# A change to a kernel

A Trainium2 kernel in raw Bass. Each change is traced through the code before it is run; then its result is given, and at the end why.

## The inputs

The reference program's inputs, by name, type and shape:

~~~text
x: float32 [8, 256, 256]
ctx_512: float32 [8, 64, 64]
L0_attn_weight: float32 [2, 256]
L0_attn_bias: float32 [256]
L0_attn_decay_value: float32 [2, 1]
L0_xattn_Wq: float32 [256, 256]
L0_xattn_Wkv_expand: float32 [512, 64]
L0_xattn_Wout: float32 [256, 256]
L0_ffn_router_w: float32 [256, 8]
L0_ffn_gate_w: float32 [8, 256, 256]
L0_ffn_up_w: float32 [8, 256, 256]
L0_ffn_down_w: float32 [8, 256, 256]
L0_ffn_shared_gate_w: float32 [256, 256]
L0_ffn_shared_up_w: float32 [256, 256]
L0_ffn_shared_down_w: float32 [256, 256]
L1_attn_W_q: float32 [256, 256]
L1_attn_W_kv: float32 [256, 256]
L1_attn_W_o: float32 [256, 256]
L1_xattn_Wq: float32 [2048, 256]
L1_xattn_w_kc_q: float32 [16, 128, 192]
L1_xattn_w_kc_kv: float32 [16, 128, 64]
L1_xattn_W_qr: float32 [16, 192, 64]
L1_xattn_W_kr: float32 [16, 64, 64]
L1_xattn_Wo: float32 [256, 2048]
L1_ffn_w_gate_up: float32 [2048, 256]
L1_ffn_w_proj: float32 [256, 1024]
~~~

## The kernel

This version passes the check below. Parts that the changes do not touch are left out, as marked.

~~~python
import concourse.bass as bass
from concourse import mybir
from contextlib import ExitStack
import numpy as np
F32, F16, BF16, I32 = mybir.dt.float32, mybir.dt.float16, mybir.dt.bfloat16, mybir.dt.int32
ALU = mybir.AluOpType
ACT = mybir.ActivationFunctionType
AX = mybir.AxisListType
P = 128
NB, S, D = 8, 256, 256
T = S // P
C = D // P
L, DC = 64, 64
NH = 16
HD = D // NH
NP = NH // 2
NE = 8
KQ, DCQ, R = 128, 192, 64
FH = 1024
GRP = 64
# ... lines 21 to 26 stand in the diff
HEADS = 2
NPREP = 8
# ... lines 29 to 35 left out
def constants():
# ... lines 37 to 78 left out
    back = np.stack([np.cos(w), -np.sin(w)], 1) / HD
    back[:, 1, 0] = alt / HD
    for name, a in (("dft", fwd), ("dft_back", back)):
        full = np.zeros((NH, HD, NH, 2, 8))
        for q in range(NH):
            full[q, :, q, :, :] = a
# ... lines 85 to 91 stand in the diff
    def __init__(self, q, own):
        self.q, self.own, self.steps, self.passed = q, own, 0, {}
    def wait_ge(self, sem, value):
        if self.passed.get(sem.num, 0) < value:
            self.q.wait_ge(sem, value)
            self.passed[sem.num] = value
# ... lines 98 to 101 left out
class Plan:
# ... lines 103 to 109 stand in the diff
    EDGE = {"PE": 20, "ACT": 8, "DVE": 8, "POOL": 10, "SP": 0, "AIR": 0}
    def __init__(self):
        self.parts = {}
    def add(self, name, u, g, engine, length, after=(), rank=0.0, banks=0, until=None):
        self.parts[(name, u, g)] = (engine, length, [k for k in after if k], rank, banks, until)
    def settle(self, n_banks, passes):
        then = {k: [] for k in self.parts}
        for k, (_, _, after, _, _, _) in self.parts.items():
# ... lines 118 to 155 left out
        for k, (e, _, after, _, _, _) in self.parts.items():
# ... lines 157 to 212 left out
def lay_plan():
    p = Plan()
    every = range(NB)
    def chain(name, u, g, after, rank, pe=48, hi=60, lo=68, lo_on="DVE"):
# ... lines 217 to 255 left out
    last_of = {"e": "ed_lo", "h": "ho_lo", "f": "fw_c"}
    for n, (kind, i) in enumerate(turns):
# ... lines 258 to 269 stand in the diff
            before = [("ho_lo", 0, i - 1)] if i else []
            p.add("hk", 0, i, "PE", 25, [("in_h", 0, i), ("in_mix", 0, 0)] + before, rank, 1, ("hk_c", 0, i))
# ... lines 272 to 283 left out
        else:
# ... lines 285 to 289 left out
            for n2 in range(4):
                p.add("f_q", 0, 4 * i + n2, "POOL", 164, [("f_q", 0, 4 * i + n2 - 1) if n2 else ("f_gt", 0, i)], rank)
            p.add("fw", 0, i, "PE", 40, [("f_q", 0, 4 * i + 3), ("in_const", 0, 0)], rank, 1, ("fw_c", 0, i))
# ... lines 293 to 305 stand in the diff
        p.add("ctx_lo", u, 0, "DVE", 28, [("ctx_hi", u, 0)], k)
# ... lines 307 to 345 left out
        before = [("rk_seen", u - 1, 0)] if u else []
        p.add("rk_seen", u, 0, "DVE", 45, [("rt_hot", u, 0)] + before, k - 0.5)
        p.add("rk", u, 0, "PE", 20, [("rt_hot", u, 0)] + before, k - 0.5, 1, ("rk_slot", u, 0))
# ... lines 349 to 355 stand in the diff
            p.add("sh_h", u, m, "DVE", 88, [("sh_t", u, m)], late)
        p.add("hs_hi", u, 0, "ACT", 63, [("sh_h", u, 1)], late)
        p.add("hs_lo", u, 0, "POOL", 120, [("hs_hi", u, 0)], late)
        p.add("proj", u, 2, "PE", 136, [("hs_lo", u, 0), ("ps_lo", 0, 2)], late, 1, ("res", u, 2))
# ... lines 360 to 369 stand in the diff
        k = 10 + 0.1 * n
        o = n - ELANES if n >= ELANES else None
        gate = [("tb_tile", 0, 0), ("in_zero", 0, 0)] + [("in_sent", u, 0) for u in every]
        if n < LANES:
            gate += prepared
        p.add("x_ld", n, 0, "SP", 160, gate + ([("x_in_st", o, 0)] if o is not None else []), k)
        p.add("x_in", n, 0, "AIR", 250, [("x_ld", n, 0)])
        chain("x_t", n, 0, [("x_in", n, 0)], k, pe=28, hi=38, lo=42)
        p.add("x_gu", n, 0, "PE", 137, [("x_t_lo", n, 0)] + [("ed_lo", 0, e) for e in range(NE)], k, 1, ("x_h", n, 0))
# ... lines 379 to 385 left out
    for u in range(NB, 2 * NB):
        i = u - NB
        o = u - LANES if i >= LANES else None
# ... lines 389 to 395 stand in the diff
        p.add("in", u, 0, "AIR", 250, [("ld", u, 0)])
        p.add("ld_ctx", u, 0, "SP", 90, gate + [old("rope")], k)
# ... lines 398 to 462 left out
def build(nc, A, K, out):
    ctx = ExitStack()
    with ctx:
        program(nc, A, K, out, ctx)
def program(nc, A, K, out, ctx):
    plan = lay_plan()
    sems = {}
    def sem(name):
        if name not in sems:
            sems[name] = ctx.enter_context(nc.semaphore(name))
# ... lines 473 to 475 left out
    def done(name, u, g=0):
        return says(name), plan.place[(name, u, g)]
    def sb(name, shape, dt=F32):
        return ctx.enter_context(nc.sbuf_tensor(name, shape, dt))
    class Area:
        def __init__(self, name, size):
            self.t, self.at, self.size = sb(name, [P, size // 4], F32), 0, size
        def tile(self, shape, dt=F32, rows=P):
            n = int(np.prod(shape)) * (4 if dt in (F32, I32) else 2)
            n4 = -(-n // 4)
            a = self.t[0:rows, self.at // 4:self.at // 4 + n4]
            self.at += -(-n4 * 4 // 32) * 32
            assert self.at <= self.size, (self.at, self.size)
            if dt != F32:
                a = a.bitcast(dt)
            if len(shape) > 1:
                names = "abcd"[:len(shape)]
                a = a.rearrange("p (" + " ".join(names) + ") -> p " + " ".join(names), **dict(zip(names, shape)))
            return a
        def pair(self, shape, dt=F16, rows=P):
            return self.tile(shape, dt, rows), self.tile(shape, dt, rows)
        def back(self, at=0):
            self.at = at
            return self
    k = Box()
    k.nc, k.A, k.K, k.out, k.plan, k.says, k.done = nc, A, K, out, plan, says, done
    late = ("dft", "dft_back", "decay_steps", "decay_mask", "tile_no", "expert_no", "region_edges", "no_rows")
# ... lines 503 to 506 left out
    k.first = ("identity", "all_ones")
    k.late = late
# ... lines 509 to 523 left out
    k.one = sb("one", [P, 1])[:]
# ... lines 525 to 535 stand in the diff
    k.w_o0 = wide.pair([C, D])
    k.w_router = wide.pair([C, NE])
    stage_at = wide.at
    k.W = []
    for n in range(2):
        W = Box()
        at = wide.at
        stage = wide.tile([1536])
# ... lines 544 to 578 left out
    pre.raw_o1 = wide.tile([C, D])
# ... lines 580 to 604 stand in the diff
        B.hf = B.y.rearrange("p t n -> p (t n)")
        B.rden = a.tile([8, 2])
        B.sg = B.ph[0].bitcast(F32)
        B.xs = B.pf.rearrange("p (t n) -> p t n", t=T)
        B.hot = a.tile([T, NE], F16)
        B.cnt = a.tile([NE], F16)
        B.slot = a.tile([T], I32)
# ... lines 612 to 620 stand in the diff
    tab.edge, tab.hot, tab.pick = a.tile([NW, NE + 1]), a.tile([NW, NE]), a.tile([NW, NE])
    tab.cnt, tab.nt, tab.ones8, tab.ends = (a.tile([NE]) for n in range(4))
    tab.cnt_i = a.tile([NE], I32)
    tab.begin, tab.last_at, tab.late_by = (a.tile([NE]) for n in range(3))
    tab.ex, tab.first, tab.mine, tab.cap = (a.tile([NT]) for n in range(4))
    tab.r_base, tab.r_last, tab.r_late = (a.tile([NW]) for n in range(3))
# ... lines 627 to 633 stand in the diff
        k.X.append(X)
    assert wide.at <= EARLY
    for n in range(LANES):
        if n < 2:
# ... lines 638 to 644 stand in the diff
            for a_ in pool_:
                if a_.at + -(-size // 32) * 32 <= a_.size:
                    return a_.tile(shape, dt, rows)
            raise AssertionError("no room")
        area = tile([4608])
        def part(at, words, dt=F32):
# ... lines 651 to 653 left out
        B.x, B.y, B.got = (tile([T, D]) for m in range(3))
        B.xT = (tile([C, S], F16), tile([C, S], F16))
        B.ss = tile([2 * S])
        B.ctx, B.kv, B.rot = (tile([DC]) for m in range(3))
        B.kv2 = tile([P])
        B.kvd = (tile([P + 2], F16), tile([P], F16))
        B.kvT = (tile([P], F16), tile([P], F16))
        B.n2, B.rs, B.rt = (tile([T, 2 * NH]) for m in range(3))
        B.mx = tile([T, NH])
        B.mT = tile([S], BF16)
        B.rden = tile([2, T, 2])
        B.inv = tile([T])
        B.stats, B.mv = tile([T, 6]), tile([T, 2])
        B.rstd, B.mean, B.shift = (tile([T]) for m in range(3))
        B.qc, B.kn = (part(512 * m, 512).rearrange(tn, t=T) for m in (1, 2))
        B.qk = part(512, 1024).rearrange("p (a t n) -> p a t n", a=2, t=T)
        B.sq = part(1536, 1024).rearrange(tn, t=T)
        B.direct, B.cross = B.sq[:, 0, :].rearrange(tn, t=T), B.sq[:, 1, :].rearrange(tn, t=T)
        B.kns = tuple(part(2560 + 256 * m, 256, F16).rearrange(tn, t=T) for m in range(2))
        B.vT = tuple(part(3072 + 256 * m, 256, F16).rearrange(tn, t=C) for m in range(2))
        B.oT = B.qT = tuple(part(1024 * m, 1024, F16).rearrange("p (g n) -> p g n", g=NP // 2) for m in range(2))
        B.hT = tuple(part(1024 * m, 1024, F16).rearrange("p (m n) -> p m n", n=S) for m in range(2))
        B.ph, B.pl = ([part(2048 + 256 * (2 * m + r), 256, F16) for r in range(2)] for m in range(2))
        B.pf = part(3072, 512)
        B.of = part(3584, 512).rearrange("p (n t e) -> p n t e", n=2, t=T)
# ... lines 679 to 685 stand in the diff
        return psum[plan.banks[(name, u, g)][n]]
    k.bank = bank
    k.sent = nc.dram_tensor("sent_rows", (NE * REGION, D), F32).ap()
# ... lines 689 to 695 stand in the diff
        k.stage_no[turn] = n
# ... lines 697 to 703 left out
def lands(k, kind, i):
    n = k.stage_no[kind, i]
# ... lines 706 to 712 stand in the diff
    def rows(a):
        return a.rearrange("(c p) n -> p c n", p=P)
    def load(out, in_, s):
        nc.sync.dma_start(out, in_).then_inc(s, 16)
# ... lines 717 to 739 left out
    def ld_spec(u, g):
# ... lines 741 to 743 left out
        load(pre.raw_o1, rows(A["L1_attn_W_o"]), dma["spec"])
        load(pre.dftb, K["dft_back"][0], dma["spec"])
# ... lines 746 to 752 stand in the diff
        n = k.stage_no[kind, i] - 2
        if n >= 0:
            before, at = TURNS[n]
            sp.wait_ge(*done({"e": "ed_lo", "h": "ho_lo", "f": "fw_c"}[before], 0, at))
# ... lines 757 to 779 left out
    def unit_rows(a, u):
        return a[u:u + 1, :, :].rearrange("a (t p) n -> p (a t) n", p=P)
# ... lines 782 to 825 stand in the diff
        load(X.x, k.sent[bass.ds(row, P), :], dma["row"][n % ELANES])
    def x_st(n, g):
        sp.wait_ge(*done("x_out", n))
        load(k.made[n * P:(n + 1) * P, :], k.X[n % ELANES].x, dma["made"][n % ELANES])
    def st(u, g):
        sp.wait_ge(*done("ln_x", u, 3))
# ... lines 832 to 836 left out
    for n in range(LANES):
        sp.wait_ge(dma["lane_out"][n], 16 * NB // LANES)
# ... lines 839 to 845 left out
def tensor_program(k, pe):
    nc, kc, dma, done, says, lane = k.nc, k.kc, k.dma, k.done, k.says, k.lane
    pre, mm = k.pre, nc.tensor.matmul
    def bank(name, u, g=0, n=0):
        before = k.plan.room[(name, u, g)][n]
# ... lines 851 to 904 left out
    def hk(u, j):
        pe.wait_ge(dma["mix"], 16 * 9)
        pe.wait_ge(*lands(k, "h", j))
        if j:
            pe.wait_ge(*done("ho_lo", 0, j - 1))
        W = k.W[k.stage_no["h", j] % 2]
        flip(bank("hk", 0, j), [(n * DC, R, W.kr[:, n, :]) for n in range(HEADS)]).then_inc(says("hk"), 1)
# ... lines 912 to 951 left out
    def turn(u, n):
# ... lines 953 to 965 stand in the diff
        pe.wait_ge(*done("ctx_lo", u))
# ... lines 967 to 971 left out
    def proj(u, n):
        B = lane(u)
# ... lines 974 to 1005 left out
        last.then_inc(says("proj"), 1)
    def q(u, g):
        B = lane(u)
# ... lines 1009 to 1016 left out
        else:
            pe.wait_ge(*done("turn_lo", u, 1))
            pe.wait_ge(*done("ho_lo", 0, NPREP - 1))
# ... lines 1020 to 1025 left out
    def max(u, g):
        B = lane(u)
# ... lines 1028 to 1040 left out
        else:
            t, half = g // 2, g % 2
# ... lines 1043 to 1055 left out
        B = lane(u)
# ... lines 1057 to 1077 left out
    def pv(u, g):
        B, r = lane(u), g % 2
# ... lines 1080 to 1104 left out
        B = lane(u)
# ... lines 1106 to 1113 left out
    def rt(u, g):
        B = lane(u)
# ... lines 1116 to 1122 left out
    def rk(u, g):
        B = lane(u)
# ... lines 1125 to 1137 left out
    def sh(u, m):
        B = lane(u)
# ... lines 1140 to 1146 left out
    def tb(u, g):
# ... lines 1148 to 1155 left out
            pe.wait_ge(*done("tb_tile", 0))
# ... lines 1157 to 1183 left out
        B = lane(u)
# ... lines 1185 to 1195 left out
        B = lane(u)
# ... lines 1197 to 1209 left out
        B = lane(u)
# ... lines 1211 to 1213 left out
        for half in range(2):
# ... lines 1215 to 1223 left out
        B = lane(u)
# ... lines 1225 to 1235 left out
def scalar_program(k, act):
    nc, kc, dma, done, says, lane, bank = k.nc, k.kc, k.dma, k.done, k.says, k.lane, k.bank
# ... lines 1238 to 1254 left out
    def ps_hi(u, n):
        act.wait_ge(dma["shared"], 16 * 4)
# ... lines 1257 to 1279 left out
    def ed_hi(u, e):
# ... lines 1281 to 1283 left out
        fn(k.w_ed[0][:, e, :], W.ed.rearrange("p c n -> p (c n)"), ACT.Copy).then_inc(says("ed_hi"), 1)
    def hk_c(u, j):
        act.wait_ge(*done("hk", 0, j))
        fn(k.krT, bank("hk", 0, j)[0:R, 0:HEADS * DC], ACT.Copy).then_inc(says("hk_c"), 1)
# ... lines 1288 to 1298 left out
    def hq_hi(u, j):
        act.wait_ge(*done("hc", 0, j))
        at = j * HEADS * DC
        fn(k.w_lq[0][:, :, at:at + HEADS * DC], bank("hc", 0, j)[:, 0:D].rearrange(cn, c=C), ACT.Copy).then_inc(says("hq_hi"), 1)
    def ho_hi(u, j):
        act.wait_ge(*done("hq_lo", 0, j))
# ... lines 1305 to 1314 left out
    def ln_x(u, n):
        B = lane(u)
        act.wait_ge(*done("ln_pow", u, n))
        if u >= NB + LANES and n == 0:
            act.wait_ge(dma["lane_out"][u % LANES], 16)
# ... lines 1320 to 1324 left out
        last.then_inc(says("ln_x"), 1)
# ... lines 1326 to 1344 stand in the diff
        act.wait_ge(*done("kv_klo", u))
# ... lines 1346 to 1350 left out
    def q_hi(u, g):
# ... lines 1352 to 1359 stand in the diff
    def mt_c(u, g):
        act.wait_ge(*done("mt", u))
        fn(lane(u).mT[0:NH, :], bank("mt", u)[0:NH, 0:S], ACT.Copy).then_inc(says("mt_c"), 1)
    def scores(u, g):
        return bank("sc", u, g) if u >= NB else bank("sc", u, 0, g)
    def ex_h(u, g):
        act.wait_ge(*done("sc", u, g if u >= NB else 0))
        if g > 1:
            act.wait_ge(*done("pv", u, g - 2))
        fn(lane(u).ph[g % 2], scores(u, g)[:, :], ACT.Exp, scale=0.25 if u < NB else 1.0).then_inc(says("ex_h"), 1)
    def ex_f(u, g):
# ... lines 1371 to 1378 stand in the diff
        act.wait_ge(*done("ot", u, g))
# ... lines 1380 to 1383 left out
    def rt_gate(u, g):
        B = lane(u)
        act.wait_ge(*done("rt_top", u))
        fn(B.score, B.top, ACT.Tanh, scale=0.5).then_inc(says("rt_gate"), 1)
    def sh_t(u, m):
        act.wait_ge(*done("sh", u, m))
        if m:
            act.wait_ge(*done("sh_h", u, m - 1))
        fn(lane(u).sg, bank("sh", u, m)[:, 0:S], ACT.Tanh, scale=0.5).then_inc(says("sh_t"), 1)
    def hs_hi(u, g):
        B = lane(u)
        act.wait_ge(*done("sh_h", u, 1))
        fn(B.oT[0], B.hf.rearrange(cn, c=C), ACT.Copy).then_inc(says("hs_hi"), 1)
    def x_t_hi(n, g):
        act.wait_ge(*done("x_t", n))
        fn(k.X[n % ELANES].xT[0], bank("x_t", n)[:, 0:D], ACT.Copy).then_inc(says("x_t_hi"), 1)
    def x_tan(n, g):
        act.wait_ge(*done("x_gu", n))
        fn(k.X[n % ELANES].tmp, bank("x_gu", n)[:, 0:D], ACT.Tanh, scale=0.5).then_inc(says("x_tan"), 1)
    def x_b_hi(n, g):
        act.wait_ge(*done("x_b", n))
        fn(k.X[n % ELANES].hT[0], bank("x_b", n)[:, 0:D], ACT.Copy).then_inc(says("x_b_hi"), 1)
    def x_out(n, g):
        act.wait_ge(*done("x_dn", n))
        fn(k.X[n % ELANES].x, bank("x_dn", n)[:, 0:D], ACT.Copy, scale=0.5).then_inc(says("x_out"), 1)
    def kd_hi(u, g):
        B = lane(u)
        act.wait_ge(*done("rope", u))
        if u >= NB + LANES:
            act.wait_ge(*done("pv", u - LANES, 3))
# ... lines 1414 to 1426 left out
        B = lane(u)
# ... lines 1428 to 1432 left out
    def gu_t(u, g):
        act.wait_ge(says("gu"), 2 * k.plan.place[("gu", u, g)] - 1)
        if g:
            act.wait_ge(*done("hf", u, g - 1))
        fn(lane(u).sg, bank("gu", u, g, 0)[:, :], ACT.Tanh, scale=0.5).then_inc(says("gu_t"), 1)
    def hf_hi(u, g):
        B = lane(u)
        act.wait_ge(*done("hf", u, g))
        fn(B.hT[0][:, 2 * g:2 * g + 2, :].rearrange("p m n -> p (m n)"), B.hf, ACT.Copy).then_inc(says("hf_hi"), 1)
    def sq(u, g):
        B = lane(u)
        act.wait_ge(*done("hf", u, g))
# ... lines 1445 to 1448 left out
        fn(B.s1 if g else B.ss, B.hf, ACT.Square).then_inc(says("sq"), 1)
# ... lines 1450 to 1454 left out
def vector_program(k, dve):
    nc, kc, dma, done, says, lane, bank = k.nc, k.kc, k.dma, k.done, k.says, k.lane, k.bank
# ... lines 1457 to 1508 left out
    def eg_lo(u, e):
        dve.wait_ge(*done("eg_hi", 0, e))
# ... lines 1511 to 1516 stand in the diff
        hi, lo = cut(k.w_lq, ALL, ALL, slice(j * HEADS * DC, (j + 1) * HEADS * DC))
        rest(lo, bank("hc", 0, j)[:, 0:D].rearrange(cn, c=C), hi).then_inc(says("hq_lo"), 1)
    def ho_lo(u, j):
        dve.wait_ge(*done("ho_hi", 0, j))
        rest(k.w_lo[1][:, j, :], bank("hc", 0, j)[:, D:2 * D], k.w_lo[0][:, j, :]).then_inc(says("ho_lo"), 1)
    def groups(ap):
        return ap.rearrange("p (g n) -> p g n", n=GRP)
    def f_sc(u, i):
        W = k.W[k.stage_no["f", i] % 2]
        dve.wait_ge(*done("f_16", 0, i))
        dve.step(V.tensor_reduce(W.sc32, groups(W.w16), AX.X, ALU.add, apply_absolute_value=True))
        dve.step(V.tensor_scalar(W.sc16, W.sc32, 1.0 / GRP, None, ALU.mult))
        dve.step(V.tensor_scalar(W.sc16, W.sc16, 1e-8, None, ALU.max))
        V.tensor_scalar(W.sc32, W.sc16, 257.0 / 512.0, None, ALU.mult).then_inc(says("f_sc"), 1)
    def f_gt(u, i):
        W, ng = k.W[k.stage_no["f", i] % 2], FW // GRP
        th_b = W.sc32.unsqueeze(2).broadcast_to([P, ng, GRP])
        dve.wait_ge(*done("f_sc", 0, i))
        V.scalar_tensor_tensor(groups(W.qa), groups(W.w16), 1.0, th_b, ALU.mult, ALU.is_gt)
        V.scalar_tensor_tensor(groups(W.qb), groups(W.w16), -1.0, th_b, ALU.mult, ALU.is_gt).then_inc(says("f_gt"), 1)
    def ln(u, n):
        B = lane(u)
        dve.wait_ge(*done("res", u, n))
# ... lines 1540 to 1548 left out
        B = lane(u)
        dve.wait_ge(*done("turn_hi", u, n))
        rest(B.xT[1], bank("turn", u, n)[:, :].rearrange(cn, c=C), B.xT[0]).then_inc(says("turn_lo"), 1)
    def ctx_lo(u, g):
        B = lane(u)
        dve.wait_ge(*done("ctx_hi", u))
        rest(B.ctxT[1], bank("ctx", u)[0:DC, 0:P], B.ctxT[0]).then_inc(says("ctx_lo"), 1)
    def kv_klo(u, g):
        B = lane(u)
        dve.wait_ge(*done("kv_khi", u))
        rest(B.kT[1], bank("kv", u)[:, 0:C * L], B.kT[0]).then_inc(says("kv_klo"), 1)
    def kv_vlo(u, g):
        B = lane(u)
# ... lines 1562 to 1568 left out
    def res(u, n):
        B = lane(u)
        tn = "p (t n) -> p t n"
        if u < NB:
            dve.wait_ge(*done("proj", u, n))
# ... lines 1574 to 1576 left out
                last = V.scalar_tensor_tensor(B.y, ps, 1.0, B.y, ALU.mult, ALU.add)
# ... lines 1578 to 1584 stand in the diff
            dve.wait_ge(*done("proj", u, n))
            last = V.scalar_tensor_tensor(B.y, bank("proj", u, n)[:, :].rearrange(tn, t=T), 1.0, B.x, ALU.mult, ALU.add)
        else:
            dve.wait_ge(*done("rm_pow", u))
            dve.step(V.tensor_scalar(B.inv, B.inv, 0.5, None, ALU.mult))
            dve.wait_ge(*done("proj", u, n))
            for t in range(T):
                last = V.scalar_tensor_tensor(B.y[:, t, :], bank("proj", u, n)[:, t * D:(t + 1) * D], B.inv[:, t:t + 1], B.x[:, t, :], ALU.mult, ALU.add)
        last.then_inc(says("res"), 1)
    def q_lo(u, g):
        B, b = lane(u), bank("q", u, g)
# ... lines 1596 to 1599 left out
            rest(B.qT[1][:, g, :], b[:, :], B.qT[0][:, g, :]).then_inc(says("q_lo"), 1)
# ... lines 1601 to 1608 stand in the diff
            o, b = lane(u).mx[:, g // 2, g % 2 * 8:g % 2 * 8 + 8], bank("max", u, g)[:, :].rearrange("p (h k) -> p h k", k=L)
        V.tensor_reduce(o, b, AX.X, ALU.max).then_inc(says("max_v"), 1)
    def of(u, g):
        B = lane(u)
        if u < NB:
            dve.wait_ge(*done("pv", u, 2 * g + 1))
# ... lines 1615 to 1621 left out
        else:
            dve.wait_ge(*done("pv", u, g))
# ... lines 1624 to 1634 left out
        B, b = lane(u), bank("ot", u, g)
# ... lines 1636 to 1640 left out
    wide = [P, T, NE]
    def rt_top(u, g):
        B = lane(u)
        dve.wait_ge(*done("rt", u))
        dve.step(V.tensor_copy(B.lg, bank("rt", u)[:, 0:T * NE].rearrange("p (t e) -> p t e", t=T)))
        V.tensor_reduce(B.top, B.lg, AX.X, ALU.max).then_inc(says("rt_top"), 1)
# ... lines 1647 to 1654 stand in the diff
        dve.step(V.tensor_reduce(B.first, B.lg, AX.X, ALU.min))
        V.tensor_tensor(B.hot, kc["expert_m8"], B.first.unsqueeze(2).broadcast_to(wide), ALU.is_equal).then_inc(says("rt_hot"), 1)
    def rt_xs(u, g):
        B = lane(u)
        dve.wait_ge(*done("rt_gate", u))
        dve.step(V.tensor_scalar(B.score, B.score, 0.5, 0.5, ALU.mult, ALU.add))
        V.tensor_tensor(B.xs, B.x, B.score.unsqueeze(2).broadcast_to([P, T, D]), ALU.mult).then_inc(says("rt_xs"), 1)
    def rk_seen(u, g):
        B = lane(u)
        dve.wait_ge(*done("rt_hot", u))
        if u:
            dve.wait_ge(*done("rk_seen", u - 1))
# ... lines 1667 to 1669 left out
        V.tensor_tensor(k.seen[u + 1], B.cnt, k.seen[u], ALU.add).then_inc(says("rk_seen"), 1)
# ... lines 1671 to 1678 stand in the diff
        V.tensor_copy(k.slot_of[:, u * T:(u + 1) * T], B.first)
        V.tensor_copy(B.slot, B.first).then_inc(says("rk_slot"), 1)
# ... lines 1681 to 1684 left out
    def sh_h(u, m):
        B = lane(u)
        dve.wait_ge(*done("sh_t", u, m))
# ... lines 1688 to 1694 stand in the diff
        dve.step(V.tensor_scalar(tab.cnt_i, tab.cnt_i, 7, None, ALU.logical_shift_right))
        dve.step(V.tensor_copy(tab.nt, tab.cnt_i))
        V.tensor_tensor_scan(tab.ends, tab.ones8, tab.nt, 0.0, ALU.mult, ALU.add).then_inc(says("tb_cnt"), 1)
    def tb_tile(u, g):
        dve.wait_ge(*done("tb_cnt", 0))
        dve.wait_ge(dma["tab"], 16 * 3)
        past, tmp, ex, first, mine, cap = tab.past, tab.tmp, tab.ex, tab.first, tab.mine, tab.cap
# ... lines 1702 to 1720 left out
        V.tensor_copy(k.tile_exp, ex[0:1, :]).then_inc(says("tb_tile"), 1)
    def tb_tok(u, g):
        for v in range(NB):
            dve.wait_ge(*done("rk_slot", v))
        dve.wait_ge(*done("tb_tile", 0))
# ... lines 1726 to 1741 left out
        V.tensor_tensor(k.made_at, k.slot_of, tab.r_base, ALU.add).then_inc(says("tb_tok"), 1)
# ... lines 1743 to 1755 left out
        B = lane(u)
# ... lines 1757 to 1759 left out
        B = lane(u)
# ... lines 1761 to 1764 left out
        B = lane(u)
# ... lines 1766 to 1777 left out
    def nr_k(u, g):
        B = lane(u)
# ... lines 1780 to 1783 left out
        V.tensor_tensor(v, v, B.rs[:, :, NH:2 * NH].unsqueeze(3).broadcast_to([P, T, NH, 16]), ALU.mult).then_inc(says("nr_k"), 1)
    def cs_x(u, g):
        B, b = lane(u), bank("cs", u)
# ... lines 1787 to 1795 left out
        B = lane(u)
        dve.wait_ge(*done("vt_hi", u))
        rest(B.vT[1], bank("vt", u)[:, :].rearrange(cn, c=C), B.vT[0]).then_inc(says("vt_lo"), 1)
    def hf(u, g):
        B = lane(u)
# ... lines 1801 to 1806 left out
        V.tensor_tensor(B.hf, B.sg, bank("gu", u, g, 1)[:, :], ALU.mult).then_inc(says("hf"), 1)
    def rm_v(u, g):
        B = lane(u)
# ... lines 1810 to 1816 left out
def pool_program(k, pool):
    nc, kc, dma, done, says, lane = k.nc, k.kc, k.dma, k.done, k.says, k.lane
# ... lines 1819 to 1831 left out
        B = lane(u)
# ... lines 1833 to 1835 left out
    def kv_bd(u, g):
# ... lines 1837 to 1843 stand in the diff
            last = G.tensor_tensor(B.kp[half], B.kT[half].rearrange("p (m k) -> p m k", m=C).unsqueeze(2).broadcast_to([P, C, 2, L]),
                                   kc["odd_rows"].unsqueeze(1).unsqueeze(3).broadcast_to([P, C, 2, L]), ALU.mult)
        last.then_inc(says("kv_bd"), 1)
# ... lines 1847 to 1855 stand in the diff
        pool.wait_ge(*done("ex_h", u, g))
        pool.wait_ge(*done("ex_f", u, g))
        if g > 1:
            pool.wait_ge(*done("pv", u, g - 2))
        G.tensor_tensor(B.pl[r], B.pf, B.ph[r], ALU.subtract).then_inc(says("ex_l"), 1)
    def rk_send(u, g):
        B = lane(u)
        pool.wait_ge(*done("rk_slot", u))
# ... lines 1864 to 1875 stand in the diff
        pool.wait_ge(*done("tb_tok", 0))
        if u >= NB + LANES:
            pool.wait_ge(*done("res", u - LANES, 0))
        for s in range(T):
            G.indirect_dma_start(B.got[:, s, :], None, k.made[:, :], bass.IndirectOffsetOnAxis(ap=k.made_at[:, i * T + s:i * T + s + 1], axis=0)
                                 ).then_inc(dma["got"][u % LANES], 16)
    def f_q(u, n):
# ... lines 1883 to 1886 left out
        else:
            pool.wait_ge(*done("f_gt", 0, i))
# ... lines 1889 to 1897 left out
        last.then_inc(says("f_q"), 1)
# ... lines 1899 to 1905 stand in the diff
        else:
# ... lines 1907 to 1916 left out
        B = lane(u)
        pool.wait_ge(*done("kd_hi", u))
        G.tensor_tensor(B.kvd[1], B.kv2, B.kvd[0][:, 0:P], ALU.subtract).then_inc(says("kd_lo"), 1)
    def nr_q(u, g):
        B = lane(u)
# ... lines 1922 to 1925 left out
        G.tensor_tensor(v, v, B.rs[:, :, 0:NH].unsqueeze(3).broadcast_to([P, T, NH, 16]), ALU.mult).then_inc(says("nr_q"), 1)
    def nk_lo(u, g):
        B = lane(u)
# ... lines 1929 to 1931 left out
        B = lane(u)
# ... lines 1933 to 1938 left out
    def hs_lo(u, g):
        B = lane(u)
        pool.wait_ge(*done("hs_hi", u))
        G.tensor_tensor(B.oT[1], B.hf.rearrange("p (c n) -> p c n", c=C), B.oT[0], ALU.subtract).then_inc(says("hs_lo"), 1)
    def hf_lo(u, g):
        B = lane(u)
        pool.wait_ge(*done("hf_hi", u, g))
        hi, lo = (x[:, 2 * g:2 * g + 2, :].rearrange("p m n -> p (m n)") for x in B.hT)
        G.tensor_tensor(lo, B.hf, hi, ALU.subtract).then_inc(says("hf_lo"), 1)
    def ss(u, g):
        B = lane(u)
# ... lines 1950 to 1955 left out
        B = lane(u)
# ... lines 1957 to 1961 left out
    for n in range(LANES):
        pool.wait_ge(dma["got"][n], 32 * NB // LANES)
# ... lines 1964 to 1968 left out
def kernel(**inputs):
# ... lines 1970 to 1972 left out
    arrays, A, K = {}, {}, {}
    for name in _INS:
        a = np.ascontiguousarray(inputs[name])
        arrays["in_" + name] = a
        A[name] = nc.dram_tensor("in_" + name, a.shape, mybir.dt.from_np(a.dtype), kind="ExternalInput").ap()
# ... lines 1978 to 1988 left out
~~~

## The check

Each version is built for the chip and then run in the instruction-level simulator with its race detector on. The run must end, and the outputs must be finite and agree with the reference within bounds. A version can fail by a data race, a semaphore race, a deadlock, NaN or inf, wrong values, a read of memory that it has not written, or a refusal by the build. The simulator fills memory that was never written with NaN and refuses most reads of bytes that still belong to an earlier tile.

## Change 1, to the kernel above

~~~diff
--- before.py
+++ after.py
@@ -21,6 +21,8 @@
 NTOK = NB * S
 NW = NTOK // P
 REGION = P + NTOK
+FIRST = 5
+KEPT = 3
 LANES = 4
 ELANES = 7
 NT = (NTOK + NE * (P - 1)) // P
@@ -85,7 +87,7 @@
         full = full.reshape(C, P, D).transpose(1, 0, 2)
         c[name] = np.ascontiguousarray(full).astype(np.float32)
     return c
-TURNS = [(kind, n) for n in range(NPREP) for kind in "hef"]
+TURNS = [("e", e) for e in range(KEPT)] + [(kind, n) for n in range(NPREP) for kind in "hf"] + [("e", e) for e in range(KEPT, NE)]
 class Box:
     pass
 class Queue:
@@ -103,7 +105,7 @@
     SHARED = {"made_pe": ("pm_mm", "pt", "pd", "po", "pb"), "made_act": ("pm_hi", "pt_hi", "ps_hi", "pd_hi", "po_c", "pb_hi"),
               "made_dve": ("pm_dv", "pm_diag", "pm_w", "pm_lo", "pt_lo", "ps_lo", "pd_lo", "pb_lo"),
               "fold_pe": ("hk", "ha", "hw", "hb", "hc"), "fold_act": ("hk_c", "ha_c", "hw_c", "hb_c", "hq_hi", "ho_hi"),
-              "fold_dve": ("hq_lo", "ho_lo"), "ternary_dve": ("f_sc", "f_gt"), "table_dve": ("tb_cnt", "tb_tile", "tb_tok"),
+              "fold_dve": ("hq_lo", "ho_lo"), "ternary_dve": ("f_sc", "f_gt"), "route_dve": ("rt_top", "rt_hot", "rt_xs", "rk_seen", "rk_slot"), "table_dve": ("tb_cnt", "tb_tile", "tb_tok"),
               "expert_pe": ("x_t", "x_gu", "x_b", "x_dn"), "expert_act": ("x_t_hi", "x_tan", "x_b_hi", "x_out"),
               "expert_dve": ("x_t_lo", "x_h", "x_b_lo")}
     COUNTS = {part: sem for sem, parts in SHARED.items() for part in parts}
@@ -258,12 +260,13 @@
         rank = 0.5 + 0.25 * n
         freed = [(last_of[turns[n - 2][0]], 0, turns[n - 2][1])] if n > 1 else []
         if kind == "e":
+            over = [("in_mid", FIRST - 1, 0), ("in_sent", FIRST - 1, 0)] if i >= KEPT else []
             p.add("ld_e", 0, i, "SP", 140, freed, rank)
             p.add("in_e", 0, i, "AIR", 350, [("ld_e", 0, i)])
             p.add("eg_hi", 0, i, "ACT", 105, [("in_e", 0, i)] + early, rank)
             p.add("eg_lo", 0, i, "DVE", 122, [("eg_hi", 0, i)], rank)
             p.add("ed_hi", 0, i, "ACT", 63, [("in_e", 0, i)] + early, rank)
-            p.add("ed_lo", 0, i, "DVE", 76, [("ed_hi", 0, i), ("eg_lo", 0, i)], rank)
+            p.add("ed_lo", 0, i, "DVE", 76, [("ed_hi", 0, i), ("eg_lo", 0, i)] + over, rank)
         elif kind == "h":
             p.add("ld_h", 0, i, "SP", 360, freed, rank)
             p.add("in_h", 0, i, "AIR", 350, [("ld_h", 0, i)])
@@ -293,13 +296,13 @@
             p.add("fw_c", 0, i, "ACT", 88, [("fw", 0, i)], rank)
     prepared = [(last_of[k], 0, i) for k, i in turns[-2:]]
     for u in every:
-        o = u - LANES if u >= LANES else None
+        o = u - FIRST if u >= FIRST else None
         k = u + 0.0
         def old(name, g=0):
             return (name, o, g) if o is not None else None
-        p.add("ld", u, 0, "SP", 45, [old("res", 2), old("rt_xs")], -9.5 + 0.01 * u if u < LANES else k)
+        p.add("ld", u, 0, "SP", 45, [old("res", 2), old("rt_xs")], -9.5 + 0.01 * u if u < FIRST else k)
         p.add("in", u, 0, "AIR", 250, [("ld", u, 0)])
-        p.add("ld_ctx", u, 0, "SP", 90, [old("ctx")], -9.3 + 0.01 * u if u < LANES else k)
+        p.add("ld_ctx", u, 0, "SP", 90, [old("ctx")], -9.3 + 0.01 * u if u < FIRST else k)
         p.add("in_ctx", u, 0, "AIR", 250, [("ld_ctx", u, 0)])
         p.add("ctx", u, 0, "PE", 20, [("in_ctx", u, 0), ("in_mix", 0, 0)], k, 1, ("ctx_lo", u, 0))
         p.add("ctx_hi", u, 0, "ACT", 27, [("ctx", u, 0), old("pv", 3)], k)
@@ -349,7 +352,7 @@
         p.add("rk_slot", u, 0, "DVE", 88, [("rk", u, 0)], k - 0.5)
         p.add("rk_send", u, 0, "POOL", 200, [("rk_slot", u, 0), ("rt_xs", u, 0)], k - 0.5)
         p.add("in_sent", u, 0, "AIR", 250, [("rk_send", u, 0)])
-        late = k + (20 if u >= LANES else 0)
+        late = k + (20 if u >= FIRST else 0)
         for m in range(C):
             p.add("sh", u, m, "PE", 136, [("turn_lo", u, 2), ("ps_lo", 0, 1)], late, 1, ("sh_h", u, m))
             p.add("sh_t", u, m, "ACT", 38, [("sh", u, m), ("sh_h", u, m - 1) if m else None], late)
@@ -360,10 +363,11 @@
         p.add("res", u, 2, "DVE", 69, [("proj", u, 2)], late)
         p.add("st_mid", u, 0, "SP", 45, [("res", u, 2)], late)
         p.add("in_mid", u, 0, "AIR", 250, [("st_mid", u, 0)])
-    p.add("ld_tab", 0, 0, "SP", 140, [("pv", LANES, 3)], 6)
+    over = [("in_mid", FIRST - 1, 0), ("in_sent", FIRST - 1, 0)]
+    p.add("ld_tab", 0, 0, "SP", 140, over, 6)
     p.add("in_tab", 0, 0, "AIR", 250, [("ld_tab", 0, 0)])
     p.add("tb", 0, 0, "PE", 10, [("rk_seen", NB - 1, 0)], 6, 1, ("tb_cnt", 0, 0))
-    p.add("tb_cnt", 0, 0, "DVE", 120, [("tb", 0, 0), ("pv", LANES, 3)], 6)
+    p.add("tb_cnt", 0, 0, "DVE", 120, [("tb", 0, 0)] + over, 6)
     p.add("tb_tile", 0, 0, "DVE", 600, [("tb_cnt", 0, 0), ("in_tab", 0, 0)], 6)
     p.add("tb_tok", 0, 0, "DVE", 450, [("tb_tile", 0, 0)] + [("rk_slot", u, 0) for u in every], 22)
     for n in range(NT):
@@ -389,7 +393,7 @@
         k = 30 + i
         def old(name, g=0):
             return (name, o, g) if o is not None else None
-        gate = [("x_in_st", n, 0) for n in range(NT)] + [("in_mid", v, 0) for v in range(LANES, NB)]
+        gate = [("x_in_st", n, 0) for n in range(NT)] + [("in_mid", v, 0) for v in every]
         p.add("gt", u, 0, "POOL", 200, gate + [("tb_tok", 0, 0), old("res", 0)], k)
         p.add("in_gt", u, 0, "AIR", 200, [("gt", u, 0)])
         p.add("ld", u, 0, "SP", 45, gate + [("in_mid", i, 0), old("ln_x", 3)], k)
@@ -525,11 +529,15 @@
     k.seen = [sb(f"seen{u}", [P, NE], F16)[:] for u in range(NB + 1)]
     k.tile_rows = sb("tile_rows", [1, NT], I32)[:]
     k.tile_exp = sb("tile_exp", [1, NT], I32)[:]
-    LANE0, EARLY, LANE1 = 20672, 81280, 33000
-    first = [Area(f"first{n}", LANE0) for n in range(LANES)]
+    LANE0, EARLY, LANE1, FIFTH = 17664, 81216, 33000, 12704
+    couples = [Area(f"first{n}", 2 * LANE0) for n in range(LANES // 2)]
+    fifth = Area("fifth", FIFTH)
+    def first(n):
+        return couples[n // 2].back(n % 2 * LANE0) if n < LANES else fifth.back()
     wide = Area("wide", EARLY)
     k.w_egu = wide.pair([NE, C * 2 * D])
     k.w_ed = wide.pair([NE, C * D])
+    E_AT = wide.at - 5120
     k.w_mix = wide.pair([C, S])
     k.w_q0 = wide.pair([C, D])
     k.w_kv0 = wide.pair([2 * D], F16, DC)
@@ -580,25 +588,28 @@
     pre.dft = wide.tile([C, D])
     pre.dftb = wide.tile([C, D])
     pre.wot = wide.tile([C, D])
-    assert wide.at <= 49152
+    assert wide.at <= E_AT
+    shared = wide.back(E_AT)
     k.B = []
-    for n, a in enumerate(first):
+    for n in range(FIRST):
+        a = first(n)
         B = Box()
+        B.y = (a if n < LANES else shared).tile([T, D])
+        B.pf = (a if n < LANES else shared).tile([512])
+        B.ctx = (a if n < LANES else shared).tile([DC])
+        B.mT = (a if n < LANES else shared).tile([S], BF16)
+        small = (a if n < LANES else shared).tile([T * NH])
         B.kp = a.pair([C, 2, L])
         B.vBD = a.tile([NP, VW], F16), a.tile([NP, 2 * HD], F16)
         B.pl = [a.tile([512], F16) for r in range(2)]
-        B.x, B.y = a.tile([T, D]), a.tile([T, D])
+        B.x = a.tile([T, D])
         B.xT = a.pair([C, S])
         B.qT = a.pair([C, S])
         B.oT = B.qT
         B.ph = [a.tile([512], F16) for r in range(2)]
-        B.pf = a.tile([512])
-        B.mT = a.tile([S], BF16)
-        small = a.tile([T * NH])
         B.mx = small.rearrange("p (t h) -> p t h", t=T)
         B.lg = small[:, 0:T * NE].rearrange("p (t e) -> p t e", t=T)
         B.top, B.first, B.score = (small[:, (NE + m) * T:(NE + m + 1) * T] for m in range(3))
-        B.ctx = a.tile([DC])
         B.ctxT = (B.ph[1][0:DC, 0:P], B.pl[1][0:DC, 0:P])
         B.kT = (B.ph[0][:, 0:C * L], B.pl[0][:, 0:C * L])
         B.of = B.y
@@ -612,9 +623,10 @@
         B.stats = a.tile([T, 6])
         B.mv = a.tile([T, 2])
         B.rstd, B.mean, B.shift = (a.tile([T]) for m in range(3))
+        assert n == FIRST - 1 or a.at <= (n % 2 + 1) * LANE0
         k.B.append(B)
     tab = k.tab = Box()
-    a = first[0].back()
+    a = fifth.back()
     for name in ("tile_no", "expert_no", "region_edges"):
         kc[name] = a.tile(list(K[name][2])[1:])
     tab.past, tab.tmp = a.tile([NT, NE]), a.tile([NT, NE])
@@ -627,7 +639,7 @@
     assert a.at <= 7200
     k.X = []
     for n in range(ELANES):
-        a = wide.back(stage_at + n * 5120) if n < LANES else first[n - LANES + 1].back()
+        a = wide.back(stage_at + n * 5120) if n < LANES else first(n - LANES + 1)
         X = Box()
         X.x, X.tmp, X.h = (a.tile([D]) for m in range(3))
         X.xT, X.hT = a.pair([D]), a.pair([D])
@@ -638,7 +650,7 @@
             a = wide.back(n * LANE1)
             pool_ = [a]
         else:
-            pool_ = [first[2 * (n - 2)].back(), first[2 * (n - 2) + 1].back()]
+            pool_ = [couples[n - 2].back()]
         B = Box()
         def tile(shape, dt=F32, rows=P):
             size = int(np.prod(shape)) * (4 if dt in (F32, I32) else 2)
@@ -679,7 +691,7 @@
         B.hf, B.s1, B.sg = part(2048, 512), part(2560, 512), part(3072, 512)
         k.B.append(B)
     def lane(u):
-        return k.B[u % LANES if u < NB else LANES + u % LANES]
+        return k.B[u % FIRST if u < NB else FIRST + u % LANES]
     k.lane = lane
     psum = [ctx.enter_context(nc.psum_tensor(f"bank{i}", [P, 512], F32)) for i in range(8)]
     def bank(name, u, g=0, n=0):
@@ -689,7 +701,7 @@
     k.x_mid = nc.dram_tensor("x_mid", (NB, S, D), F32).ap()
     k.made = nc.dram_tensor("made_rows", (NT * P, D), F32).ap()
     k.dma = {n: sem("d_" + n) for n in ("mix", "cross", "const", "shared", "spec", "zero", "tab")}
-    for n, many in (("x", LANES), ("ctx", LANES), ("mid", LANES), ("sent", LANES), ("got", LANES), ("row", ELANES), ("made", ELANES), ("stage", 2), ("lane_out", LANES)):
+    for n, many in (("x", FIRST), ("ctx", FIRST), ("mid", FIRST), ("sent", FIRST), ("got", LANES), ("row", ELANES), ("made", ELANES), ("stage", 2), ("lane_out", LANES)):
         k.dma[n] = [sem(f"d_{n}{i}") for i in range(many)]
     k.stage_no = {}
     for n, turn in enumerate(TURNS):
@@ -706,7 +718,9 @@
     each = {"e": 3, "h": 8, "f": 3}
     return k.dma["stage"][n % 2], 16 * sum(each[TURNS[m][0]] for m in range(n % 2, n + 1, 2))
 def visit(u):
-    return u % NB // LANES + 1
+    return u // FIRST + 1 if u < NB else (u - NB) // LANES + 1
+def turns_of(n):
+    return len(range(n, NB, FIRST))
 def sync_program(k, sp):
     nc, A, K, kc, dma, done = k.nc, k.A, k.K, k.kc, k.dma, k.done
     pre = k.pre
@@ -746,7 +760,8 @@
     def ld_zero(u, g):
         load(k.sent.rearrange("(e r) n -> e r n", r=REGION)[:, 0:P, :], K["no_rows"][0].unsqueeze(0).broadcast_to([NE, P, D]), dma["zero"])
     def ld_tab(u, g):
-        sp.wait_ge(*done("pv", LANES, 3))
+        sp.wait_ge(dma["mid"][FIRST - 1], 16)
+        sp.wait_ge(dma["sent"][FIRST - 1], 32)
         for name in ("tile_no", "expert_no", "region_edges"):
             load(kc[name], K[name][0], dma["tab"])
     def stage_free(kind, i):
@@ -782,44 +797,45 @@
     def opened(u):
         for n in range(ELANES):
             sp.wait_ge(dma["made"][n], 16 * len(range(n, NT, ELANES)))
-        for n in range(LANES):
-            sp.wait_ge(dma["mid"][n], 16 * NB // LANES)
+        for n in range(FIRST):
+            sp.wait_ge(dma["mid"][n], 16 * turns_of(n))
     def ld(u, g):
-        B, n = k.lane(u), u % LANES
+        B = k.lane(u)
         if u < NB:
-            if u >= LANES:
-                sp.wait_ge(*done("res", u - LANES, 2))
-                sp.wait_ge(*done("rt_xs", u - LANES))
-            load(B.x, unit_rows(A["x"], u), dma["x"][n])
+            if u >= FIRST:
+                sp.wait_ge(*done("res", u - FIRST, 2))
+                sp.wait_ge(*done("rt_xs", u - FIRST))
+            load(B.x, unit_rows(A["x"], u), dma["x"][u % FIRST])
         else:
             opened(u)
             if u >= NB + LANES:
                 sp.wait_ge(*done("ln_x", u - LANES, 3))
-            load(B.y, unit_rows(k.x_mid, u - NB), dma["x"][n])
+            load(B.y, unit_rows(k.x_mid, u - NB), dma["x"][u % LANES])
     def ld_ctx(u, g):
-        B, n = k.lane(u), u % LANES
+        B, s = k.lane(u), dma["ctx"][u % FIRST if u < NB else u % LANES]
         if u >= NB:
             opened(u)
             if u >= NB + LANES:
                 sp.wait_ge(*done("rope", u - LANES))
-        elif u >= LANES:
-            sp.wait_ge(*done("ctx", u - LANES))
+        elif u >= FIRST:
+            sp.wait_ge(*done("ctx", u - FIRST))
         for half in range(2):
-            load(B.ctx[half * L:(half + 1) * L, :], A["ctx_512"][u % NB, :, :], dma["ctx"][n])
+            load(B.ctx[half * L:(half + 1) * L, :], A["ctx_512"][u % NB, :, :], s)
     def st_mid(u, g):
         sp.wait_ge(*done("res", u, 2))
-        load(unit_rows(k.x_mid, u), k.lane(u).y, dma["mid"][u % LANES])
+        load(unit_rows(k.x_mid, u), k.lane(u).y, dma["mid"][u % FIRST])
     def x_ld(n, g):
         X = k.X[n % ELANES]
         sp.wait_ge(*done("tb_tile", 0))
         sp.wait_ge(dma["zero"], 16)
-        for l in range(LANES):
-            sp.wait_ge(dma["sent"][l], 32 * NB // LANES)
+        for l in range(FIRST):
+            sp.wait_ge(dma["sent"][l], 32 * turns_of(l))
         if n < LANES:
             for i in (NPREP - 2, NPREP - 1):
                 sp.wait_ge(*done("fw_c", 0, i))
                 sp.wait_ge(*done("ho_lo", 0, i))
-            sp.wait_ge(*done("ed_lo", 0, NE - 1))
+            for e in (NE - 2, NE - 1):
+                sp.wait_ge(*done("ed_lo", 0, e))
         if n >= ELANES:
             sp.wait_ge(dma["made"][n % ELANES], 16 * (n // ELANES))
         row = nc.sync.value_load(k.tile_rows[0:1, n:n + 1], min_val=0, max_val=NE * REGION - P)
@@ -953,13 +969,13 @@
         B = lane(u)
         if u < NB and n == 0:
             pe.wait_ge(dma["mix"], 16 * 9)
-            pe.wait_ge(dma["x"][u % LANES], 16 * visit(u))
+            pe.wait_ge(dma["x"][u % FIRST], 16 * visit(u))
         else:
             pe.wait_ge(*done("ln_x", u, n if u >= NB else n - 1))
         flip(bank("turn", u, n), square(B.x)).then_inc(says("turn"), 1)
     def ctx(u, g):
         pe.wait_ge(dma["mix"], 16 * 9)
-        pe.wait_ge(dma["ctx"][u % LANES], 32 * visit(u))
+        pe.wait_ge(dma["ctx"][u % FIRST], 32 * visit(u))
         flip(bank("ctx", u), [(0, DC, lane(u).ctx)]).then_inc(says("ctx"), 1)
     def kv(u, g):
         B = lane(u)
@@ -1326,19 +1342,19 @@
     def turn_hi(u, n):
         B = lane(u)
         act.wait_ge(*done("turn", u, n))
-        if u < NB and n == 0 and u >= LANES:
-            act.wait_ge(*done("sh", u - LANES, 1))
-            act.wait_ge(*done("rt", u - LANES))
+        if u < NB and n == 0 and u >= FIRST:
+            act.wait_ge(*done("sh", u - FIRST, 1))
+            act.wait_ge(*done("rt", u - FIRST))
         fn(B.xT[0], bank("turn", u, n)[:, :].rearrange(cn, c=C), ACT.Copy).then_inc(says("turn_hi"), 1)
     def ctx_hi(u, g):
         act.wait_ge(*done("ctx", u))
-        if u >= LANES:
-            act.wait_ge(*done("pv", u - LANES, 3))
+        if u >= FIRST:
+            act.wait_ge(*done("pv", u - FIRST, 3))
         fn(lane(u).ctxT[0], bank("ctx", u)[0:DC, 0:P], ACT.Copy).then_inc(says("ctx_hi"), 1)
     def kv_khi(u, g):
         act.wait_ge(*done("kv", u))
-        if u >= LANES:
-            act.wait_ge(*done("sh_h", u - LANES, 1))
+        if u >= FIRST:
+            act.wait_ge(*done("sh_h", u - FIRST, 1))
         fn(lane(u).kT[0], bank("kv", u)[:, 0:C * L], ACT.Copy).then_inc(says("kv_khi"), 1)
     def kv_vhi(u, g):
         B = lane(u)
@@ -1352,8 +1368,8 @@
         B, b = lane(u), bank("q", u, g)
         act.wait_ge(*done("q", u, g))
         if u < NB:
-            if u >= LANES:
-                act.wait_ge(*done("proj", u - LANES, 2))
+            if u >= FIRST:
+                act.wait_ge(*done("proj", u - FIRST, 2))
             fn(B.qT[0], b[:, :].rearrange(cn, c=C), ACT.Copy).then_inc(says("q_hi"), 1)
         else:
             fn(B.qT[0][:, g, :], b[:, :], ACT.Copy).then_inc(says("q_hi"), 1)
@@ -1371,8 +1387,8 @@
         act.wait_ge(*done("sc", u, g if u >= NB else 0))
         if g:
             act.wait_ge(*done("ex_l", u, g - 1))
-        elif NB > u >= LANES:
-            act.wait_ge(dma["sent"][u % LANES], 32 * (visit(u) - 1))
+        elif NB > u >= FIRST:
+            act.wait_ge(dma["sent"][u % FIRST], 32 * (visit(u) - 1))
         fn(lane(u).pf, scores(u, g)[:, :], ACT.Exp, scale=0.25 if u < NB else 1.0).then_inc(says("ex_f"), 1)
     def ot_hi(u, g):
         B, b = lane(u), bank("ot", u, g)
@@ -1511,6 +1527,9 @@
         rest(k.w_egu[1][:, e, :], k.W[k.stage_no["e", e] % 2].eg.rearrange("p c n -> p (c n)"), k.w_egu[0][:, e, :]).then_inc(says("eg_lo"), 1)
     def ed_lo(u, e):
         dve.wait_ge(*done("ed_hi", 0, e))
+        if e >= KEPT:
+            dve.wait_ge(dma["mid"][FIRST - 1], 16)
+            dve.wait_ge(dma["sent"][FIRST - 1], 32)
         rest(k.w_ed[1][:, e, :], k.W[k.stage_no["e", e] % 2].ed.rearrange("p c n -> p (c n)"), k.w_ed[0][:, e, :]).then_inc(says("ed_lo"), 1)
     def hq_lo(u, j):
         dve.wait_ge(*done("hq_hi", 0, j))
@@ -1578,7 +1597,7 @@
             else:
                 last = V.scalar_tensor_tensor(B.y, ps, 1.0 if n == 1 else 0.5, B.x, ALU.mult, ALU.add)
         elif n == 0:
-            dve.wait_ge(dma["x"][u % LANES], 16 * (visit(u) + NB // LANES))
+            dve.wait_ge(dma["x"][u % LANES], 16 * (turns_of(u % LANES) + visit(u)))
             dve.wait_ge(dma["got"][u % LANES], 32 * visit(u))
             last = V.tensor_tensor(B.y, B.y, B.got, ALU.add)
         elif n < 3:
@@ -1601,8 +1620,8 @@
     def max_v(u, g):
         if u < NB:
             dve.wait_ge(*done("max", u))
-            if u >= LANES:
-                dve.wait_ge(*done("rk_slot", u - LANES))
+            if u >= FIRST:
+                dve.wait_ge(*done("rk_slot", u - FIRST))
             o, b = lane(u).mx[:, :, g * 4:(g + 1) * 4], bank("max", u, 0, g)[:, :].rearrange("p (t h k) -> p t h k", t=T, k=L)
         else:
             dve.wait_ge(*done("max", u, g))
@@ -1647,8 +1666,8 @@
     def rt_hot(u, g):
         B = lane(u)
         dve.wait_ge(*done("rt_top", u))
-        if u >= LANES:
-            dve.wait_ge(*done("rk", u - LANES))
+        if u >= FIRST:
+            dve.wait_ge(*done("rk", u - FIRST))
         dve.wait_ge(dma["const"], 16 * k.n_const)
         dve.step(V.tensor_tensor(B.lg, B.lg, B.top.unsqueeze(2).broadcast_to(wide), ALU.is_equal))
         dve.step(V.tensor_tensor(B.lg, B.lg, kc["expert_m8"], ALU.mult))
@@ -1671,8 +1690,8 @@
     def rk_slot(u, g):
         B = lane(u)
         dve.wait_ge(*done("rk", u))
-        if u >= LANES:
-            dve.wait_ge(dma["sent"][u % LANES], 32 * (visit(u) - 1))
+        if u >= FIRST:
+            dve.wait_ge(dma["sent"][u % FIRST], 32 * (visit(u) - 1))
         dve.step(V.tensor_tensor(B.lg, bank("rk", u)[:, 0:T * NE].rearrange("p (t e) -> p t e", t=T), kc["region_base"], ALU.add))
         dve.step(V.tensor_tensor(B.lg, B.lg, B.hot, ALU.mult))
         dve.step(V.tensor_reduce(B.first, B.lg, AX.X, ALU.add))
@@ -1688,7 +1707,8 @@
         swiglu(bank("sh", u, m), B.sg, B.hf[:, m * S:(m + 1) * S]).then_inc(says("sh_h"), 1)
     def tb_cnt(u, g):
         dve.wait_ge(*done("tb", 0))
-        dve.wait_ge(*done("pv", LANES, 3))
+        dve.wait_ge(dma["mid"][FIRST - 1], 16)
+        dve.wait_ge(dma["sent"][FIRST - 1], 32)
         dve.step(V.tensor_copy(tab.cnt, bank("tb", 0)[:, 0:NE]))
         dve.step(V.memset(tab.ones8, 1.0))
         dve.step(V.tensor_scalar(tab.cnt_i, tab.cnt, float(P - 1), None, ALU.add))
@@ -1837,7 +1857,7 @@
         B = lane(u)
         pool.wait_ge(*done("kv_klo", u))
         pool.wait_ge(dma["const"], 16 * k.n_const)
-        if u < LANES:
+        if u < FIRST:
             G.memset(B.mT, 0.0)
             G.tensor_copy(B.vBD[0][:, :, 2 * HD:VW], kc["half_rows"].unsqueeze(1).broadcast_to([P, NP, 2]))
         for half in range(2):
@@ -1847,9 +1867,9 @@
     def xb(u, g):
         B = lane(u)
         pool.wait_ge(dma["mix"], 16 * 9)
-        pool.wait_ge(dma["x"][u % LANES], 16 * visit(u))
-        if u >= LANES:
-            pool.wait_ge(dma["mid"][u % LANES], 16 * (visit(u) - 1))
+        pool.wait_ge(dma["x"][u % FIRST], 16 * visit(u))
+        if u >= FIRST:
+            pool.wait_ge(dma["mid"][u % FIRST], 16 * (visit(u) - 1))
         G.tensor_tensor(B.y, B.x, k.bias_row.unsqueeze(1).broadcast_to([P, T, D]), ALU.add).then_inc(says("xb"), 1)
     def ex_l(u, g):
         B, r = lane(u), g % 2
@@ -1864,12 +1884,12 @@
         pool.wait_ge(*done("rt_xs", u))
         for t in range(T):
             G.indirect_dma_start(k.sent[:, :], bass.IndirectOffsetOnAxis(ap=B.slot[:, t:t + 1], axis=0), B.xs[:, t, :],
-                                 None).then_inc(dma["sent"][u % LANES], 16)
+                                 None).then_inc(dma["sent"][u % FIRST], 16)
     def opened():
         for n in range(ELANES):
             pool.wait_ge(dma["made"][n], 16 * len(range(n, NT, ELANES)))
-        for n in range(LANES):
-            pool.wait_ge(dma["mid"][n], 16 * NB // LANES)
+        for n in range(FIRST):
+            pool.wait_ge(dma["mid"][n], 16 * turns_of(n))
     def gt(u, g):
         B, i = lane(u), u - NB
         opened()
@@ -1899,7 +1919,7 @@
     def rope(u, g):
         B, h = lane(u), DC // 2
         opened()
-        pool.wait_ge(dma["ctx"][u % LANES], 32 * (visit(u) + NB // LANES))
+        pool.wait_ge(dma["ctx"][u % LANES], 32 * (turns_of(u % LANES) + visit(u)))
         if u < NB + LANES:
             G.memset(B.mT, 0.0)
             G.tensor_copy(B.kvd[0][:, P:P + 2], kc["half_rows"])
~~~

### Trace

1. Hunks in order.
- FIRST = 5 and KEPT = 3 are new. TURNS becomes e0..e2, then h/f 0..7, then e3..e7.
- `rt_top`, `rt_hot`, `rt_xs`, `rk_seen`, `rk_slot` share the semaphore "route_dve".
- Plan: `over` on ed_lo and the tables; first-phase reuse distance 5; `late` from u = 5; the phase-2 gate takes every in_mid.
- Memory: two couples of 2*17664 bytes plus `fifth`. E_AT is the lower limit of a part of `wide`. In each first-phase lane y, pf, ctx, mT and small move to the front; for lane 4 they lie in `wide`. `tab` moves to `fifth`. X areas 4..6 and the pools of phase-2 lanes 2 and 3 use the couples.
- Semaphores x, ctx, mid, sent get five entries, with `visit` and `turns_of`.
- sync, tensor, scalar, vector and pool waits are renumbered. ed_lo, ld_tab and tb_cnt get DMA waits.

2. Turn order and stages. There are 3 + 16 + 5 = 24 turns; indices 22 and 23 are e6 and e7. `stage_free` looks two turns back through TURNS, and `lands` sums over TURNS, so both follow the new order. x_ld for n < 4 waits fw_c and ho_lo 6 and 7 and ed_lo 6 and 7. Those are the last users of both stage halves. Closed by `for e in (NE - 2, NE - 1)`.

3. Shared semaphore. All five parts run on DVE, and the printed waiters use `done`, which returns a place in the shared count. Increments come from one engine, which the Trainium skill (PSUM page) calls strict FIFO. How `place` is numbered is left out, but the existing shared groups are used through the same function. No printed line counts one of the five by hand.

4. DMA counts. turns_of(0..4) = 2, 2, 2, 1, 1, total 8.
- Unit 5: x[0], visit 2, wait 32; its load is the second on x[0]. Unit 7: x[2], wait 32.
- Unit 8: x[0], wait 16*(2+1) = 48, after two first-phase loads and its own. Unit 11: x[3], 16*(1+1) = 32. Unit 15: x[3], 16*(1+2) = 48.
- ctx is the same with 32 per visit: unit 11 waits 64. `got` stays at four entries, two visits each.
- sent[l] is awaited at 32*turns_of(l): 64, 64, 64, 32, 32. All match.

5. Does lane 4's part in `wide` hit live weights? w_egu is 2*16384 = 32768 bytes and w_ed is 2*8192, so wide.at = 49152 and E_AT = 44032. w_ed[1] starts at 40960 with 1024 bytes per expert; expert 3 begins at 44032. The shared tiles take 2048 + 2048 + 256 + 512 + 128 = 4992 bytes, ending at 49024. Experts 0..2 stay clear. Only unit 4 uses lane 4. For e >= 3, ed_lo waits mid[4] >= 16, so y has been read, and sent[4] >= 32, so xs in pf has been read. rk_slot(4), which uses small, precedes the send. ctx and mT are consumed on the way to those. Closed by the two waits in `ed_lo`.

6. ed_lo(3) needs unit 4's proj 2 and the h preparation. Routing and the shared expert of unit 4 use w_router and the `ps` weights, not the expert weights. No dependency of unit 4 on e3 is printed. The `pre` size against 44032 cannot be formed, since most tiles are left out.

7. Space in lanes. Per lane: 4992 for the front tiles; kp 1024; vBD 544 + 512, the first with VW = 34 read from the two extra columns; pl 2048; x 2048; xT 2048; qT 2048; ph 2048. That gives 17312. The small tail is rden 64, hot 32, cnt 32, slot 32, stats 64, mv 32 and three T-vectors 96, together 352. The total is 17664 = LANE0. Lane 4 needs 12672 against 12704. Both fit as far as printed.

8. Tables on `fifth`. ld_tab and tb_cnt wait mid[4] and sent[4], so unit 4 is finished with the front of that area (kp, vBD, pl, x). The phase-2 lanes lie in `wide` and the couples, so they do not touch `tab`. Closed by those waits.

9. X areas 4..6: whose bytes do they cover now? `first(n - LANES + 1)` gives n = 4: lane 1, n = 5: lane 2, n = 6: lane 3, each at the lane's base. X.x [D] takes bytes 0..1023, tmp 1024..2047, h 2048..3071, xT and hT to 5119. Before the change a lane began with kp, vBD and pl, 4128 bytes, dead after the unit's last pv; y began at 6176, past X. Now B.y is bytes 0..2047 and pf 2048..4095. So X.x and X.tmp lie exactly on B.y, and h plus xT on pf.

10. Who last uses B.y? Lane 1 serves units 1 and 6, lane 2 units 2 and 7, lane 3 unit 3. For unit 6, sh_h writes hf (= y), hs_hi and hs_lo read it, res(6,2) writes y, and `load(unit_rows(k.x_mid, u), k.lane(u).y, dma["mid"][u % FIRST])` reads it by DMA. Units 6 and 7 have `late = k + 20`, ranks 26 and 27, while x_ld(4) has rank 10.4.

11. What does x_ld(4) wait for? tb_tile; zero; sent[0..4] complete; the n < LANES branch is skipped; n >= ELANES is false. Then `load(X.x, ...)` writes lane 1 bytes 0..1023. `sent` frees pf (xs) but says nothing of y.

12. Is mid[1] >= 32 reached indirectly? tb_tile waits tb_cnt, which waits mid[4] >= 16, unit 4 only. Pool's xb waits mid[1] >= 16 for unit 6, i.e. unit 1's store. ed_lo waits mid[4]. The full mid counts appear only in both `opened` functions, which also wait for all `made` rows, after x_ld. Nothing printed waits for st_mid(6), st_mid(7) or st_mid(3) before x_ld(4), (5) or (6).

13. Could queue order save it? Even if st_mid(6) is issued earlier on SP, the Trainium skill (DMA page) says issue order does not order DMAs across the 16 engines, and the completion semaphore is the ordering available. A load writing y beside a store reading it is unordered. If the plan places st_mid(6) after x_ld(4), as its rank allows, res(6,2) and sh_h also collide with X.x, and x_mid or expert rows get wrong values.

14. Remaining: the phase-2 lanes over the couples begin after `opened`, which covers every mid and made. The ex_f, ctx_hi, q_hi and max_v waits at distance 5 match lane reuse.

15. Weighing. The counts, stage turns and the `wide` overlay close. The overlay of X areas 4..6 on B.y lacks any wait on mid[1], mid[2] or mid[3], on every schedule. Wrong values could follow, but the unordered DMA pair is the certain fault and is met first. The forecast is a data race in SBUF between x_ld(4..6) and st_mid (or res and sh_h) of the units in lanes 1..3.

Verdict before the run: it fails with a data race (chance of passing: 10 in 100).

### Result

The version failed with a data race.

~~~text
RaceCondition: Single-core race (core 0)
WRITE(first0) without proper synchronization with prior op READ(first0) which is Pool instruction #148, but this WRITE is only synchronized with Pool instructions through #143. The current op is SDMA packets on HWDGE queue of SP (qSPDynamicHW) engines 0,1,2,3,4,5,6,7,8,9,10,11,12,13,14,15 (#181 on engine 0).
Prior Instruction I-12720 :  PL TensorTensor wait:S[s_hs_hi]>=7 out=[dt.float16@first0_set+15952:[[17664, 128], [1, 512]]] in=[dt.float32@first0_set+4416:[[8832, 128], [1, 512]], dt.float16@first0_set+15440:[[17664, 128], [1, 512]]] op=AluOpType.subtract  update:S[s_hs_lo]++1
Current Instruction I-337 :  SP DMACopy out=[dt.float32@first0_set+4416:[[8832, 128], [1, 256]], R64[SP_bcreg0_lo:SP_bcreg0_hi]] in=[dt.float32@sent_rows_set:R[SP_tmp_335][[256, 128], [1, 256]], R64[SP_bcreg0_lo:SP_bcreg0_hi]] queue=qSPDynamicHW mode=Copy oob_is_err=True cce_op=AluOpType.bypass single_packet=False ant_dge_precooked=True  update:S[d_row4]+=16
~~~

## Trying a fix

Steps 9 to 12 found this fault. Offset 4416 floats is byte 17664, lane 1's `y`; `d_row4` is x_ld(4); `s_hs_hi>=7` is likely unit 6's hs_lo, still reading. x_ld(4..6) must wait for every st_mid of lanes 1 to 3, in queue and plan alike.

~~~diff
--- before.py
+++ after.py
@@ -377,4 +377,6 @@
         if n < LANES:
             gate += prepared
+        elif n < ELANES:
+            gate += [("in_mid", u, 0) for u in range(n - LANES + 1, NB, FIRST)]
         p.add("x_ld", n, 0, "SP", 160, gate + ([("x_in_st", o, 0)] if o is not None else []), k)
         p.add("x_in", n, 0, "AIR", 250, [("x_ld", n, 0)])
@@ -837,4 +839,6 @@
             for e in (NE - 2, NE - 1):
                 sp.wait_ge(*done("ed_lo", 0, e))
+        elif n < ELANES:
+            sp.wait_ge(dma["mid"][n - LANES + 1], 16 * turns_of(n - LANES + 1))
         if n >= ELANES:
             sp.wait_ge(dma["made"][n % ELANES], 16 * (n // ELANES))
~~~

The counts are 32, 32 and 16 on mid[1..3]. Each store follows res 2, hence hs_lo and the last compute reads of y; sent already covers pf. Later tiles in these areas follow through `made`. The plan carries the same edges, so SP should issue those stores first; no printed edge leads from an expert tile back to a first-phase unit. The risks are an order in left-out planning code and a second race hidden behind this one. Chance of passing: 80 in 100.

The patched version passed the check.

The run confirms that waiting for the full `mid` counts of lanes 1 to 3 closes the reported race and leaves no other that the check sees; the patched version was not run on a chip. The patch cures the fault: `x_ld(4)`, `x_ld(5)` and `x_ld(6)` each wait for the stores of the lane they overwrite, and those stores are themselves the last reads of y. `x_ld(4)` and `x_ld(5)` can no longer run beside the late-ranked work of units 6 and 7 respectively. Queue wait and plan edge were not tested apart; if the plan sets SP's order, which rests on left-out lines, the edge alone also puts `x_ld` behind SP's wait for `res` 2.

## Why change 1 failed

A DMA may not overwrite bytes before their last reader is done, and only a semaphore wait puts a Pool read before a load issued from SP: the Trainium skill's architecture page says engines synchronize only through semaphores. On a chip too, the row load could replace hf before Pool reads it.

Before the change `B.y` began past the 5120 bytes of X, so placement protected it. `X.hT` did reach into x, which `res` 2 reads; what ordered that is not printed.

The trace in hindsight. Steps 9 to 12 decided it; step 10 names `hs_lo` as a reader of y.

Step 15 is false in "the unordered DMA pair is the certain fault and is met first": the pair reported is a Pool read against `x_ld(4)`, and its list "(or res and sh_h)" omits `hs_lo`. The missing wait is the same. Step 13 is false in "A load writing y beside a store reading it is unordered" for packets of one ring, where a later packet's write comes after an earlier packet's read; across engines nothing orders them. The word "certain" in step 15 rests on it: with `st_mid` ahead of `x_ld` on SP, the wait for `res` 2 covers the compute reads, and the store's read comes first wherever the two DMAs' packets for a partition share a ring. Step 12's "only in both `opened` functions" holds for `mid[0]` to `mid[3]`; the 16 awaited elsewhere on `mid[4]` is already its full count. Step 9 also passes over x, which lay from byte 4128 before the change, under the end of X.

The recounted sums hold: 17312 + 352 = 17664, 12672 for lane 4, 49024 for the overlay, and the waits 48, 32 and 64. The patched version keeps the `wide` overlay and those counts, so its pass bears out step 5 in the simulator and answers what step 6 could not form, the `pre` size, and its question of a cycle. Step 3 leaned on left-out lines for `place`. Collisions of `x_ld(5)` and `x_ld(6)` were not run to a report.

To carry over. When tiles are reordered inside an area that a later phase overlays by offset, recompute which tiles now lie under each overlay and check that the first write to their bytes is ordered after the last use of the tiles there, late-ranked work and stores included.
